# A change to a kernel

A Trainium2 kernel in Tile for eight cores. Each change is traced through the code before it is run; then its result is given, and at the end why.

## The inputs

From the reference program:

~~~python
kernel_name = 'mk_prb_d2_jaxref_r8_9c1601'
~~~

The reference program's inputs, by name, type and shape, before any split over the cores:

~~~text
L0_attn_hidden_states: bfloat16 [2, 1024, 256]
L0_attn_q_w: bfloat16 [256, 256]
L0_attn_q_b: bfloat16 [256]
L0_attn_k_w: bfloat16 [256, 256]
L0_attn_k_b: bfloat16 [256]
L0_attn_v_w: bfloat16 [256, 256]
L0_attn_v_b: bfloat16 [256]
L0_attn_o_w: bfloat16 [256, 256]
L0_attn_o_b: bfloat16 [256]
L0_ffn_W_up: bfloat16 [1024, 256]
L0_ffn_W_gate: bfloat16 [1024, 256]
L0_ffn_W_down: bfloat16 [256, 1024]
L1_attn_q_w: bfloat16 [256, 256]
L1_attn_k_w: bfloat16 [256, 256]
L1_attn_v_w: bfloat16 [256, 256]
L1_attn_q_b: bfloat16 [256]
L1_attn_k_b: bfloat16 [256]
L1_attn_v_b: bfloat16 [256]
L1_attn_out_w: bfloat16 [256, 256]
L1_attn_out_b: bfloat16 [256]
L1_ffn_SU_ug: bfloat16 [256]
L1_ffn_SU_dp: bfloat16 [1024]
L1_ffn_Wscale_ug: bfloat16 [2048]
L1_ffn_Wscale_dp: bfloat16 [256]
L1_ffn_W_up: bfloat16 [1024, 256]
L1_ffn_W_gate: bfloat16 [1024, 256]
L1_ffn_W_down: bfloat16 [256, 1024]
~~~

## The kernel

This version passes the check below.

~~~python
import ml_dtypes
import numpy as np
from concourse import mybir
import concourse.bass as bass
AF = mybir.ActivationFunctionType
OP = mybir.AluOpType
AX = mybir.AxisListType
BF = mybir.dt.bfloat16
F32 = mybir.dt.float32
ALL = ("core_a", "core_b", "hbm")
GROUPS = [list(range(8))]
def input_shard_spec():
    spec = {"L0_attn_hidden_states": ("core_a", ("core_b", "hbm"), None)}
    for n in ("L0_attn_q_w", "L0_attn_k_w", "L0_attn_v_w", "L0_attn_o_w",
              "L1_attn_q_w", "L1_attn_k_w", "L1_attn_v_w", "L1_attn_out_w",
              "L0_ffn_W_up", "L0_ffn_W_gate",
              "L1_ffn_W_up", "L1_ffn_W_gate", "L1_ffn_W_down"):
        spec[n] = (ALL, None)
    spec["L0_ffn_W_down"] = (None, ALL)
    spec["L1_ffn_Wscale_dp"] = (ALL,)
    return spec
def _hadamard(n):
    h = np.ones((1, 1), np.float32)
    while h.shape[0] < n:
        h = np.block([[h, h], [h, -h]])
    return h.astype(np.float32)
def kernel(tc, ins, outs):
    nc = tc.nc
    V, S, G, PE, SP = nc.vector, nc.scalar, nc.gpsimd, nc.tensor, nc.sync
    out = outs[0]
    of = out[:, :, :].flatten_outer_dims()
    p = np.arange(128)
    h128 = _hadamard(128)
    eye = np.eye(128, dtype=np.float32)
    blk = (p[:, None] // 16 == p[None, :] // 16).astype(np.float32)
    cst_a = nc.inline_tensor(np.concatenate([eye, -eye], 1).astype(ml_dtypes.bfloat16), name="cst_a")
    cst_b = nc.inline_tensor(np.concatenate([blk, h128, -h128], 1).astype(ml_dtypes.bfloat16), name="cst_b")
    inv = 1.0 / 10000.0 ** (np.arange(0, 16, 2, dtype=np.float32) / 16)
    ang = np.arange(1024, dtype=np.float32)[None, :] * inv[p % 8][:, None].astype(np.float32)
    sgn = np.where(p % 16 < 8, -1.0, 1.0)[:, None]
    rope = np.zeros((128, 4, 2, 256), np.float32)
    rope[:, :, 0, :] = np.cos(ang).reshape(128, 4, 256)
    rope[:, :, 1, :] = (np.sin(ang) * sgn).reshape(128, 4, 256)
    rope_d = nc.inline_tensor(rope.transpose(1, 0, 2, 3).copy(), name="rope_tab")
    ET = mybir.EngineType
    with tc.sbuf_pool(name="sb", bufs=1) as sb, \
            tc.manual_schedule(engines={ET.PE, ET.Activation, ET.DVE, ET.Pool, ET.SP}):
        def T(shape, dt, name):
            return sb.tile(shape, dt, name=name)
        def mm(o, l, r, first, last=False):
            PE.matmul(o, lhsT=l, rhs=r, start=first, stop=last, skip_group_check=True)
        def fl(ap):
            return ap.rearrange("p a b -> p (a b)")
        gshape = {"easum": [128, 8, 3], "e0": [128, 8, 8, 32], "e2u": [128, 8, 256], "e2g": [128, 8, 256],
                  "ekv": [128, 8, 34], "e2b": [128, 8, 256], "e1": [128, 12, 8, 32], "e3a": [128, 8, 512], "ek0": [128, 8, 256],
                  "ev": [128, 8, 512], "ek1": [128, 8, 256], "e3b": [128, 8, 256], "fin0": [128, 8, 256],
                  "fin1": [128, 8, 256]}
        gat = {n: T(sh, F32 if n in ("easum", "ekv") else BF, n) for n, sh in gshape.items()}
        cctx = tc.collective(replica_groups=GROUPS, shared_outs=[t[:] for t in gat.values()], sems=len(gat))
        cc = cctx.__enter__()
        gsem = dict(zip(gat, cc.sems))
        def bcast(n, src, pat="R p f -> S p R f"):
            cc.remote_dma_broadcast_einops(gat[n][:], src, remote_sem=gsem[n], repeat=pat)
            cc.wait_inc(gsem[n], 16, acquire=[gat[n][:]])
        u0 = T([128, 3, 256], BF, "u0")
        SP.dma_start(out=u0[:, 0, :], in_=ins["L0_ffn_W_up"][:, :])
        SP.dma_start(out=u0[:, 1, :], in_=ins["L0_ffn_W_gate"][:, :])
        SP.dma_start(out=u0[:, 2, :].rearrange("p (t e) -> p t e", t=2),
                     in_=ins["L0_ffn_W_down"][:, :].rearrange("(t p) e -> p t e", p=128))
        ca = T([128, 256], BF, "ca")
        SP.dma_start(out=ca[:], in_=cst_a[:, :])
        wn0 = T([128, 256], BF, "wn0")
        x = T([128, 2, 256], BF, "x")
        SP.dma_start(out=x[:], in_=ins["L0_attn_hidden_states"][0, :, :].rearrange("(t p) d -> p t d", p=128))
        for i, n in enumerate(("q", "k", "v", "o")):
            (SP, SP, G, G)[i].dma_start(out=wn0[32 * i:32 * i + 32, :], in_=ins[f"L0_attn_{n}_w"][:, :])
        cbm = T([128, 384], BF, "cbm")
        ident, nident = ca[:, 0:128], ca[:, 128:256]
        mask, had, nhad = cbm[:, 0:128], cbm[:, 128:256], cbm[:, 256:384]
        rowb = T([128, 8, 256], BF, "rowb")
        V.memset(rowb[:], 0.0)
        rows = {}
        for i, n in enumerate(("L0_attn_k_b", "L0_attn_v_b", "L0_attn_q_b", "L0_attn_o_b", "L1_attn_k_b",
                               "L1_attn_v_b", "L1_attn_q_b", "L1_attn_out_b")):
            rows[n] = rowb[:, i, :]
        def row_dma(n):
            SP.dma_start(out=rows[n][0:1, :], in_=ins[n][:].unsqueeze(0))
        wn1 = T([128, 256], BF, "wn1")
        for i, n in enumerate(("q", "k", "v", "out")):
            SP.dma_start(out=wn1[32 * i:32 * i + 32, :], in_=ins[f"L1_attn_{n}_w"][:, :])
        for n in ("L0_attn_k_b", "L0_attn_v_b", "L0_attn_q_b"):
            row_dma(n)
        pid_g = G.partition_id()
        brA = T([12, 128], BF, "brA")
        wsc = ins["L1_ffn_Wscale_ug"][:].rearrange("(a r p) -> a r p", a=2, r=8)
        G.dma_start(out=brA[0:2, :].unsqueeze(1), in_=wsc[:, bass.ds(pid_g, 1), :])
        u1 = T([128, 2, 256], BF, "u1")
        SP.dma_start(out=cbm[:], in_=cst_b[:, :])
        SP.dma_start(out=brA[2:4, :], in_=ins["L1_ffn_SU_ug"][:].rearrange("(t p) -> t p", t=2))
        SP.dma_start(out=brA[4:12, :], in_=ins["L1_ffn_SU_dp"][:].rearrange("(t p) -> t p", t=8))
        SP.dma_start(out=u1[:, 0, :], in_=ins["L1_ffn_W_up"][:, :])
        SP.dma_start(out=u1[:, 1, :], in_=ins["L1_ffn_W_gate"][:, :])
        for n in ("L0_attn_o_b", "L1_attn_k_b", "L1_attn_q_b", "L1_attn_v_b"):
            row_dma(n)
        pid_sp = SP.partition_id()
        cs = T([128, 2, 256], F32, "cs")
        pos = SP.snap(pid_sp % 4)
        SP.dma_start(out=cs[:].unsqueeze(0).rearrange("a p b c -> p a b c"),
                     in_=rope_d[bass.ds(pos, 1), :, :, :].rearrange("a p b c -> p a b c"))
        d1 = T([32, 1024], BF, "d1")
        SP.dma_start(out=d1[:], in_=ins["L1_ffn_W_down"][:, :])
        dsc = T([32, 1], BF, "dsc")
        SP.dma_start(out=dsc[:], in_=ins["L1_ffn_Wscale_dp"][:].unsqueeze(1))
        row_dma("L1_attn_out_b")
        wrm = T([128, 512], BF, "wrm")
        V.memset(wrm[:], 0.0)
        ones = T([128, 256], BF, "ones")
        V.memset(ones[:], 0.0)
        V.memset(ones[0:1, :], 1.0)
        rsw = T([128, 2, 256], BF, "rsw")
        V.memset(rsw[:], 0.0)
        onesf = T([128, 128], F32, "onesf")
        V.memset(onesf[:], 1.0)
        pwr = T([128, 2], F32, "pwr")
        V.memset(pwr[:], -0.5)
        epsc = T([128, 1], F32, "epsc")
        V.memset(epsc[:], 1e-6)
        va = T([128, 2, 2, 130], BF, "va")
        V.memset(va[:, :, :, 128:130], 1.0)
        pid_v = V.partition_id()
        b4 = V.snap((pid_v // 4) * 4)
        dum = T([128, 1], F32, "dum")
        S.activation(dum[:], epsc[:], AF.Exp)
        psa = tc.psum_pool(name="psa", bufs=1)
        pa = psa.__enter__()
        nps = [0]
        def PS(bank, shape, dt, name):
            nps[0] += 1
            return pa.tile(shape, dt, name=name, tag=f"p{nps[0]}", bufs=1, offset=2048 * bank)
        def warm(n, cols=512):
            w = PS(7, [128, 512], F32, "w")
            for _ in range(n):
                mm(w[:, 0:cols], wrm[:, 0:128], wrm[:, 0:cols], True, True)
        asum = T([128, 3], F32, "asum")
        ajunk = T([128, 3, 256], BF, "ajunk")
        for i in range(3):
            S.activation(ajunk[:, i, :], u0[:, i, :], AF.Abs, accum_out=asum[:, i:i + 1])
        easum = gat["easum"]
        bcast("easum", asum[:])
        def ln_stats(src, tag):
            mv = T([128, 2, 2], F32, f"mv{tag}")
            ve = T([128, 2], F32, f"ve{tag}")
            rs = T([128, 2], F32, f"rs{tag}")
            for t in range(2):
                st = T([128, 6], F32, f"st{tag}{t}")
                V.bn_stats(out=st[:], in_=src[:, t, :])
                V.bn_aggr(out=mv[:, t, :], in_=st[:])
                V.tensor_scalar(ve[:, t:t + 1], mv[:, t, 1:2], 1e-5, None, OP.add)
                G.tensor_tensor(rs[:, t:t + 1], ve[:, t:t + 1], pwr[:, 0:1], OP.pow)
            return mv, rs
        def ln_apply(src, mv, rs, tag):
            xn = T([128, 2, 256], BF, f"xn{tag}")
            xt = T([128, 2, 256], BF, f"xt{tag}")
            pt = [PS((3, 4)[kt], [128, 2, 128], BF, f"pt{tag}{kt}") for kt in range(2)]
            for t in range(2):
                V.tensor_scalar(xn[:, t, :], src[:, t, :], mv[:, t, 0:1], rs[:, t:t + 1], OP.subtract, OP.mult)
                for kt in range(2):
                    PE.transpose(pt[kt][:, t, :], xn[:, t, 128 * kt:128 * kt + 128], ident)
            S.copy(xt[:, 0, :], fl(pt[0][:]))
            V.tensor_copy(xt[:, 1, :], fl(pt[1][:]))
            return xt
        warm(8)
        pw0 = PS(0, [128, 2, 128], BF, "pw0")
        for kt in range(2):
            PE.transpose(pw0[:, kt, :], wn0[:, 128 * kt:128 * kt + 128], ident)
        wt0 = T([128, 256], BF, "wt0")
        S.copy(wt0[:], fl(pw0[:]))
        e0 = gat["e0"]
        bcast("e0", wt0[:].rearrange("p (a c) -> p a c", c=32), "R p a c -> S p a R c")
        e0v = e0[:].rearrange("p (k m) r c -> p k m (r c)", k=2)
        mv0, rs0 = ln_stats(x, "0")
        pas = PS(1, [128, 24], F32, "pas")
        mm(pas[:], onesf[:], fl(easum[:]), True, True)
        warm(5)
        tsum = T([128, 3], F32, "tsum")
        V.tensor_reduce(tsum[:], pas[:].rearrange("p (r c) -> p c r", c=3), AX.X, OP.add)
        scl = T([128, 3], F32, "scl")
        V.tensor_scalar(scl[:], tsum[:], 1.0 / 262144.0, 1e-8, OP.mult, OP.add)
        thr = T([128, 2, 3], F32, "thr")
        V.tensor_scalar(thr[:, 0, :], scl[:], 0.5, None, OP.mult)
        V.tensor_scalar(thr[:, 1, :], scl[:], -0.5, None, OP.mult)
        hs0 = thr[:, 0, 0:1]
        tq = T([128, 3, 2, 256], BF, "tq")
        wt2 = T([128, 3, 256], BF, "wt2")
        def quant(i, bank):
            V.tensor_scalar(tq[:, i, 0, :], u0[:, i, :], thr[:, 0, i:i + 1], None, OP.is_gt)
            V.tensor_scalar(tq[:, i, 1, :], u0[:, i, :], thr[:, 1, i:i + 1], None, OP.is_lt)
            pw2 = PS(bank, [128, 2, 128], F32, "pw2")
            for h in range(2):
                mm(pw2[:, h, :], tq[:, i, 0, 128 * h:128 * h + 128], ident, h == 0)
                mm(pw2[:, h, :], tq[:, i, 1, 128 * h:128 * h + 128], nident, False, True)
            S.copy(wt2[:, i, :], fl(pw2[:]))
            bcast(("e2u", "e2g", "e2b")[i], wt2[:, i, :])
        quant(0, 2)
        xt0 = ln_apply(x, mv0, rs0, "0")
        quant(1, 5)
        e2 = [gat["e2u"][:].rearrange("p r (k c) -> p r k c", k=2), gat["e2g"][:].rearrange("p r (k c) -> p r k c", k=2)]
        e2b = gat["e2b"]
        vb = T([128, 8, 16, 32], BF, "vb")
        V.memset(vb[:, :, :, 16:32], 0.0)
        V.memset(vb[:, :, :, 16:17], 1.0)
        pw1 = PS(0, [128, 2, 128], BF, "pw1")
        for kt in range(2):
            PE.transpose(pw1[:, kt, :], wn1[:, 128 * kt:128 * kt + 128], ident)
        wt1 = T([128, 2, 192], BF, "wt1")
        S.copy(wt1[:, :, 0:128], pw1[:])
        wsrc = pw1[:, :, 0:64].rearrange("p k (g a d) -> p k g a d", a=2, d=8)
        wsv = wt1[:, :, 128:192].rearrange("p k (g a d) -> p k g a d", a=2, d=8)
        for a in range(2):
            S.copy(wsv[:, :, :, a, :], wsrc[:, :, :, 1 - a, :])
        e1 = gat["e1"]
        e1v = e1[:].rearrange("p (k m) r c -> p k m (r c)", k=2)
        warm(2)
        h0 = T([128, 8, 256], BF, "h0")
        th = T([128, 4, 512], BF, "th")
        ta = T([128, 4, 512], BF, "ta")
        gg = T([128, 4, 512], BF, "gg")
        def ffn0_mm(i, fp, bank):
            pf = PS(bank, [128, 2, 256], F32, "pf")
            for f in range(2):
                for kt in range(2):
                    mm(pf[:, f, :], e2[i][:, 2 * fp + f, kt, :], xt0[:, kt, :], kt == 0 and f == 0, kt == 1)
            return pf
        def ffn0_up(fp, bank):
            pf = ffn0_mm(0, fp, bank)
            S.activation(th[:, fp, :], fl(pf[:]), AF.Tanh, scale=hs0)
            V.scalar_tensor_tensor(ta[:, fp, :], th[:, fp, :], 1.0, fl(pf[:]), OP.add, OP.mult)
        def ffn0_gate(fp, bank, eng):
            pf = ffn0_mm(1, fp, bank)
            S.activation(gg[:, fp, :], fl(pf[:]), AF.Copy, scale=cprod[:])
            eng.tensor_tensor(fl(h0[:, 2 * fp:2 * fp + 2, :]), ta[:, fp, :], gg[:, fp, :], OP.mult)
        pk = [PS((1, 5)[t], [128, 256], F32, f"pk{t}") for t in range(2)]
        pv0 = PS(3, [128, 2, 256], F32, "pv0")
        mk = T([128, 2, 256], F32, "mk")
        kp = T([128, 2, 256], BF, "kp")
        for t in range(2):
            mm(pk[t][:], ones[:, 0:128], rows["L0_attn_k_b"], True)
            for kt in range(2):
                mm(pk[t][:], xt0[:, kt, 128 * t:128 * t + 128], e0v[:, kt, 1, :], False, kt == 1)
            S.activation(mk[:, t, :], pk[t][:], AF.Relu, scale=-1.0)
            S.activation(mk[:, t, :], mk[:, t, :], AF.Exp, scale=-1.0)
            V.scalar_tensor_tensor(kp[:, t, :], pk[t][:], 0.0, mk[:, t, :], OP.max, OP.add)
        for t in range(2):
            mm(pv0[:, t, :], ones[:, 0:128], rows["L0_attn_v_b"], t == 0)
            for kt in range(2):
                mm(pv0[:, t, :], xt0[:, kt, 128 * t:128 * t + 128], e0v[:, kt, 2, :], False, kt == 1)
        S.copy(va[:, :, :, 0:128], pv0[:].rearrange("p t (m c) -> p t m c", m=2))
        ffn0_up(0, 2)
        pc = PS(1, [128, 2, 130], F32, "pc")
        for t in range(2):
            for m in range(2):
                mm(pc[:, m, :], kp[:, t, 128 * m:128 * m + 128], va[:, t, m, :], m == 0 and t == 0, t == 1)
        kvm = T([128, 2, 128], F32, "kvm")
        V.tensor_tensor(kvm[:], pc[:, :, 0:128], mask.unsqueeze(1).to_broadcast([128, 2, 128]), OP.mult)
        kvs = T([128, 2, 17], F32, "kvs")
        V.tensor_copy(kvs[:, :, 16:17], pc[:, :, 128:129])
        V.tensor_reduce(kvs[:, :, 0:16], kvm[:].rearrange("p m (h e) -> p m e h", h=8), AX.X, OP.add)
        ekv = gat["ekv"]
        bcast("ekv", fl(kvs[:]))
        ffn0_up(1, 0)
        cprod = T([128, 1], F32, "cprod")
        V.tensor_scalar(cprod[:], scl[:, 0:1], scl[:, 1:2], scl[:, 2:3], OP.mult, OP.mult)
        V.tensor_scalar(cprod[:], cprod[:], 0.5, None, OP.mult)
        pq = PS(4, [128, 2, 256], F32, "pq")
        for m in range(2):
            mm(pq[:, m, :], rows["L0_attn_q_b"][:, 128 * m:128 * m + 128], ones[:, :], m == 0)
            for kt in range(2):
                mm(pq[:, m, :], e0v[:, kt, 0, 128 * m:128 * m + 128], xt0[:, kt, :], False, kt == 1)
        mq = T([128, 2, 256], F32, "mq")
        qp = T([128, 2, 256], BF, "qp")
        S.activation(mq[:], pq[:], AF.Relu, scale=-1.0)
        S.activation(mq[:], mq[:], AF.Exp, scale=-1.0)
        V.scalar_tensor_tensor(fl(qp[:]), fl(pq[:]), 0.0, fl(mq[:]), OP.max, OP.add)
        ffn0_up(2, 5)
        quant(2, 7)
        bcast("e1", wt1[:].rearrange("p a (m c) -> p (a m) c", c=32), "R p a c -> S p a R c")
        kvt = T([128, 34], F32, "kvt")
        V.tensor_reduce(kvt[:], ekv[:, bass.ds(b4, 4), :].rearrange("p r f -> p f r"), AX.X, OP.add)
        kvtv = kvt[:].rearrange("p (m f) -> p m f", m=2)
        kbd = T([128, 2, 136], BF, "kbd")
        maskv = mask.rearrange("p (h e) -> p h e", h=8)
        for m in range(2):
            V.tensor_scalar(kbd[:, m, 128:136], maskv[:, :, 0], kvtv[:, m, 16:17], None, OP.mult)
            V.tensor_tensor(kbd[:, m, 0:128].rearrange("p (h e) -> p h e", h=8), maskv,
                            kvtv[:, m, 0:16].unsqueeze(1).to_broadcast([128, 8, 16]), OP.mult)
        ffn0_gate(0, 2, G)
        ffn0_up(3, 3)
        an = T([128, 2, 256], BF, "an")
        rz0 = T([128, 2, 2, 8], F32, "rz0")
        pn = []
        for t in range(2):
            pn.append(PS((1, 4)[t], [128, 2, 136], F32, f"pn{t}"))
            for m in range(2):
                mm(pn[t][:, m, :], qp[:, m, 128 * t:128 * t + 128], kbd[:, m, :], m == 0, True)
        ffn0_gate(1, 0, G)
        for t in range(2):
            V.tensor_scalar(rz0[:, t, :, :], pn[t][:, :, 128:136], 1e-6, None, OP.add)
        for t in range(2):
            V.reciprocal(rz0[:, t, :, :], rz0[:, t, :, :])
        for t in range(2):
            for m in range(2):
                V.tensor_tensor(an[:, t, 128 * m:128 * m + 128].rearrange("p (h e) -> p h e", h=8),
                                pn[t][:, m, 0:128].rearrange("p (h e) -> p h e", h=8),
                                rz0[:, t, m, :].unsqueeze(2).to_broadcast([128, 8, 16]), OP.mult)
        ffn0_gate(2, 2, V)
        y0 = PS(6, [128, 2, 256], F32, "y0")
        for t in range(2):
            mm(y0[:, t, :], ones[:, 0:128], rows["L0_attn_o_b"], t == 0)
            mm(y0[:, t, :], ident, x[:, t, :], False)
        pat = PS(1, [128, 2, 256], BF, "pat")
        for t in range(2):
            for m in range(2):
                PE.transpose(pat[:, m, 128 * t:128 * t + 128], an[:, t, 128 * m:128 * m + 128], ident)
        ffn0_gate(3, 5, V)
        at0 = T([128, 2, 256], BF, "at0")
        S.copy(at0[:], pat[:])
        for f in range(4):
            for t in range(2):
                mm(y0[:, t, :], h0[:, f, 128 * t:128 * t + 128], e2b[:, f, :], False)
        for t in range(2):
            for m in range(2):
                mm(y0[:, t, :], at0[:, m, 128 * t:128 * t + 128], e0v[:, m, 3, :], False)
        for f in range(4, 8):
            for t in range(2):
                mm(y0[:, t, :], h0[:, f, 128 * t:128 * t + 128], e2b[:, f, :], False, f == 7)
        pcb = PS(7, [128, 12], BF, "pcb")
        PE.transpose(pcb[:], brA[:], ident[0:12, 0:12])
        cb = T([128, 12], F32, "cb")
        S.copy(cb[:], pcb[:])
        su_ug, su_dp = cb[:, 2:4], cb[:, 4:12]
        du = T([128, 2, 128], BF, "du")
        for i in range(2):
            G.tensor_scalar(du[:, i, :], ident, cb[:, i:i + 1], (1.0 / 32.0, 1.0 / 16.0)[i], OP.mult, OP.mult)
        for i, n in enumerate(("L1_attn_k_b", "L1_attn_q_b")):
            for a in range(2):
                G.tensor_copy(rsw[0:1, i, :].rearrange("p (g a d) -> p g a d", a=2, d=8)[:, :, a, :],
                              rows[n][0:1, :].rearrange("p (g a d) -> p g a d", a=2, d=8)[:, :, 1 - a, :])
        par = T([128, 2], F32, "par")
        pm = mask.rearrange("p (a b) -> p a b", b=32)
        mv1, rs1 = ln_stats(y0, "1")
        for e in range(2):
            V.tensor_reduce(par[:, e:e + 1], pm[:, :, 16 * e:16 * e + 1].rearrange("p a b -> p (a b)"), AX.X, OP.max)
        pu1 = PS(0, [128, 4, 128], F32, "pu1")
        for i in range(2):
            for kt in range(2):
                mm(pu1[:, 2 * i + kt, :], u1[:, i, 128 * kt:128 * kt + 128], du[:, i, :], i == 0 and kt == 0, True)
        ut = T([128, 4, 128], BF, "ut")
        S.copy(ut[:], pu1[:])
        utv = ut[:].rearrange("p (i k) c -> p i k c", i=2)
        ph1 = PS(2, [128, 2, 2, 128], F32, "ph1")
        for k2 in range(2):
            for kt in range(2):
                mm(ph1[:, :, k2, :], nhad if (k2 == 1 and kt == 1) else had, utv[:, :, kt, :], k2 == 0 and kt == 0, kt == 1)
        wt3 = T([128, 2, 2, 128], BF, "wt3")
        for k2 in range(2):
            S.activation(wt3[:, :, k2, :], ph1[:, :, k2, :], AF.Copy, scale=su_ug[:, k2:k2 + 1])
        e3a = gat["e3a"]
        e3av = e3a[:].rearrange("p r (i k c) -> p r i k c", i=2, k=2)
        bcast("e3a", wt3[:].rearrange("p a b c -> p (a b c)"))
        x1 = T([128, 2, 256], F32, "x1")
        warm(4)
        xt1 = ln_apply(y0, mv1, rs1, "1")
        kT = T([128, 2, 256], BF, "kT")
        qT = T([128, 2, 256], BF, "qT")
        ek = [gat["ek0"], gat["ek1"]]
        ev = gat["ev"]
        def proj(pp, mi, n, m):
            bs = (rows[n], rsw[:, 1 - mi, :])
            for j, mm_ in enumerate((mi, mi + 4)):
                mm(pp[:, j, :], bs[j][:, 128 * m:128 * m + 128], ones[:, :], j == 0)
                for kt in range(2):
                    mm(pp[:, j, :], e1v[:, kt, mm_, 128 * m:128 * m + 128], xt1[:, kt, :], False, kt == 1)
        def ropes(dst, pp, m):
            ra = sb.tile([128, 2, 256], F32, name="ra", tag="ra", bufs=2)
            V.tensor_tensor(ra[:], pp[:], cs[:], OP.mult)
            V.tensor_tensor(dst[:, m, :], ra[:, 0, :], ra[:, 1, :], OP.add)
        qm = T([128, 2, 2, 2, 128], BF, "qm")
        def qmask(m):
            for e in range(2):
                V.tensor_scalar(qm[:, m, :, e, :], qT[:, m, :].rearrange("p (t c) -> p t c", t=2), par[:, e:e + 1], None, OP.mult)
        S.copy(x1[:], y0[:])
        pk0 = PS(0, [128, 2, 256], F32, "pk0")
        proj(pk0, 1, "L1_attn_k_b", 0)
        ropes(kT, pk0, 0)
        bcast("ek0", kT[:, 0, :])
        pv = PS(1, [128, 2, 256], F32, "pv")
        for t in range(2):
            mm(pv[:, t, :], ones[:, 0:128], rows["L1_attn_v_b"], t == 0)
            for kt in range(2):
                mm(pv[:, t, :], xt1[:, kt, 128 * t:128 * t + 128], e1v[:, kt, 2, :], False, kt == 1)
        vn = T([128, 2, 256], BF, "vn")
        S.copy(vn[:], pv[:])
        ev = gat["ev"]
        bcast("ev", fl(vn[:]))
        pq0 = PS(2, [128, 2, 256], F32, "pq0")
        proj(pq0, 0, "L1_attn_q_b", 0)
        ropes(qT, pq0, 0)
        qmask(0)
        h1 = T([128, 8, 256], BF, "h1")
        th1 = T([128, 8, 256], BF, "th1")
        gt1 = T([128, 8, 256], BF, "gt1")
        pgs = []
        def ffn1_gate(h, bank):
            pf = PS(bank, [128, 2, 256], F32, "pg")
            for f in range(2):
                for kt in range(2):
                    mm(pf[:, f, :], e3av[:, 2 * h + f, 1, kt, :], xt1[:, kt, :], kt == 0 and f == 0, kt == 1)
            S.activation(fl(th1[:, 2 * h:2 * h + 2, :]), fl(pf[:]), AF.Tanh, scale=0.5)
            pgs.append(pf)
        def ffn1_silu(h):
            V.scalar_tensor_tensor(fl(gt1[:, 2 * h:2 * h + 2, :]), fl(th1[:, 2 * h:2 * h + 2, :]), 1.0, fl(pgs[h][:]), OP.add, OP.mult)
        kb = [T([128, 4, 2, 128], BF, f"kb{m}") for m in range(2)]
        def kcopy(m):
            V.tensor_copy(kb[m][:].rearrange("p r t c -> p r (t c)"), ek[m][:, bass.ds(b4, 4), :])
        def vcopy():
            for t in range(2):
                V.tensor_copy(vb[:].rearrange("p (r t) h c -> p r t h c", t=2)[:, :, t, :, 0:16],
                              ev[:, bass.ds(b4, 4), 256 * t:256 * t + 256].rearrange("p r (h c) -> p r h c", h=16))
        ffn1_gate(0, 3)
        ffn1_gate(1, 6)
        ffn1_silu(0)
        kcopy(0)
        ffn1_silu(1)
        pk1 = PS(4, [128, 2, 256], F32, "pk1")
        proj(pk1, 1, "L1_attn_k_b", 1)
        ffn1_gate(2, 5)
        ffn1_gate(3, 7)
        ropes(kT, pk1, 1)
        bcast("ek1", kT[:, 1, :])
        y1 = None
        pus = [None] * 4
        def ffn1_up(f):
            h = f // 2
            if f % 2 == 0:
                pus[h] = PS(7, [128, 2, 256], F32, "pu")
            for kt in range(2):
                mm(pus[h][:, f % 2, :], e3av[:, f, 0, kt, :], xt1[:, kt, :], kt == 0 and f % 2 == 0, kt == 1)
            if f % 2 == 1:
                V.tensor_tensor(h1[:, 2 * h:2 * h + 2, :], gt1[:, 2 * h:2 * h + 2, :], pus[h][:], OP.mult)
        dt_ = T([128, 256], BF, "dt_")
        def down_weights():
            dscf = T([32, 1], F32, "dscf")
            V.tensor_scalar(dscf[:], dsc[:], 1.0 / 32.0, None, OP.mult)
            d1s = T([32, 1024], BF, "d1s")
            V.tensor_scalar(d1s[:], d1[:], dscf[:], None, OP.mult)
            pd1 = PS(7, [128, 8, 32], BF, "pd1")
            for t in range(8):
                PE.transpose(pd1[:, t, :], d1s[:, 128 * t:128 * t + 128], ident[0:32, 0:32])
            V.tensor_copy(dt_[:], fl(pd1[:]))
        def down_hadamard():
            ph2 = PS(7, [128, 256], F32, "ph2")
            mm(ph2[:], had, dt_[:], True, True)
            wa = T([128, 256], F32, "wa")
            wb = T([128, 256], F32, "wb")
            V.tensor_copy(wa[:], ph2[:])
            src, dst = wa, wb
            for g in (1, 2, 4):
                sv = src[:].rearrange("p (a b c) -> p a b c", b=2, c=32 * g)
                dv = dst[:].rearrange("p (a b c) -> p a b c", b=2, c=32 * g)
                V.tensor_tensor(dv[:, :, 0, :], sv[:, :, 0, :], sv[:, :, 1, :], OP.add)
                V.tensor_tensor(dv[:, :, 1, :], sv[:, :, 0, :], sv[:, :, 1, :], OP.subtract)
                src, dst = dst, src
            wt4 = T([128, 8, 32], BF, "wt4")
            V.tensor_tensor(wt4[:], src[:].rearrange("p (t c) -> p t c", t=8),
                            su_dp.unsqueeze(2).to_broadcast([128, 8, 32]), OP.mult)
            bcast("e3b", fl(wt4[:]))
        e3b = gat["e3b"]
        e3bv = e3b[:].rearrange("p r (t c) -> p r t c", t=8)
        def ffn1_down(i):
            nonlocal y1
            if i == 0:
                y1 = PS(6, [128, 2, 256], F32, "y1")
                for t in range(2):
                    mm(y1[:, t, :], ones[:, 0:128], rows["L1_attn_out_b"], t == 0)
                return
            f = i - 1
            for t in range(2):
                mm(y1[:, t, :], h1[:, f, 128 * t:128 * t + 128], e3bv[:, :, f, :], False)
        pq1 = [None]
        def q1(j):
            if j == 0:
                pq1[0] = PS(7, [128, 2, 256], F32, "pq1")
            bs = (rows["L1_attn_q_b"], rsw[:, 1, :])
            mm(pq1[0][:, j, :], bs[j][:, 128:256], ones[:, :], j == 0)
            for kt in range(2):
                mm(pq1[0][:, j, :], e1v[:, kt, 4 * j, 128:256], xt1[:, kt, :], False, kt == 1)
            if j == 1:
                ropes(qT, pq1[0], 1)
                qmask(1)
                kcopy(1)
        fin = [gat["fin0"], gat["fin1"]]
        chunks = [(qt, m, jp, kp2) for qt in range(2) for m in range(2) for jp in range(2) for kp2 in range(4)]
        prs = [None] * 32
        po = {}
        def scores(ci):
            qt, m, jp, kp2 = chunks[ci]
            s = PS(2 * (ci % 2), [128, 2, 2, 256], F32, "s")
            for kt in range(2):
                for j in range(2):
                    r0 = 32 * (2 * jp + j)
                    mm(s[:, j, kt, :], kb[m][r0:r0 + 32, kp2, kt, :],
                       qm[r0:r0 + 32, m, qt, :, :].rearrange("p a b -> p (a b)"), kt == 0, True)
            prs[ci] = sb.tile([128, 2, 2, 2, 128], BF, name="pr", tag="pr", bufs=7)
            S.activation(prs[ci][:].rearrange("p a b c d -> p (a b c d)"),
                         s[:].rearrange("p a b c -> p (a b c)"), AF.Exp, scale=0.25)
        def values(ci):
            qt, m, jp, kp2 = chunks[ci]
            if jp == 0 and kp2 == 0:
                po[qt, m] = PS(4 + m, [128, 2, 128], F32, "po")
            for kt in range(2):
                for j in range(2):
                    for e in range(2):
                        c = 2 * j + e
                        mm(po[qt, m][32 * c:32 * c + 32, jp, :], vb[:, 2 * kp2 + kt, 8 * m + 4 * jp + c, :],
                           prs[ci][:, j, kt, e, :], jp == 0 and kp2 == 0 and kt == 0, kp2 == 3 and kt == 1)
        ost = {}
        def norm_a(qt, m):
            o = T([128, 2, 128], BF, f"oT{qt}{m}")
            (S.copy if qt == 1 and m == 1 else V.tensor_copy)(o[:], po[qt, m][:])
            ost[qt, m] = o
        def norm_b(qt, m):
            pt = PS(4 + m, [128, 2, 4, 32], BF, "pto")
            for g in range(2):
                PE.transpose(pt[:, g, :, :].rearrange("p a b -> p (a b)"), ost[qt, m][:, g, :], ident)
            rz = T([128, 2, 4], F32, f"rz{qt}{m}")
            V.reciprocal(rz[:], pt[:, :, :, 16])
            on = T([128, 2, 4, 16], BF, f"on{qt}{m}")
            V.tensor_tensor(on[:], pt[:, :, :, 0:16], rz[:].unsqueeze(3).to_broadcast([128, 2, 4, 16]), OP.mult)
            ost[qt, m] = on
        def norm_c(qt, m):
            pt = PS(4 + m, [128, 128], BF, "ptc")
            PE.transpose(pt[:], ost[qt, m][:].rearrange("p a b c -> p (a b c)"), ident)
            ot = T([128, 128], BF, f"ot{qt}{m}")
            V.tensor_copy(ot[:], pt[:])
            ost[qt, m] = ot
        def norm_d(qt, m):
            mm(y1[:, qt, :], ost[qt, m][:], e1v[:, m, 3, :], False, m == 1)
        def store(qt):
            res = T([128, 256], BF, f"res{qt}")
            V.tensor_tensor(res[:], y1[:, qt, :], x1[:, qt, :], OP.add)
            bcast(f"fin{qt}", res[:])
            SP.dma_start(out=of.rearrange("(r t p) d -> t p r d", t=2, p=128)[qt], in_=fin[qt][:])
        side = {i: [] for i in range(32)}
        side[1].append(lambda: ffn1_silu(2))
        side[2].append(lambda: ffn1_silu(3))
        side[3].append(lambda: q1(0))
        side[4].append(lambda: q1(1))
        for f in range(8):
            side[5 + f].append(lambda f=f: ffn1_up(f))
        side[14].append(down_weights)
        side[15].append(down_hadamard)
        for i in range(9):
            side[18 + i].append(lambda i=i: ffn1_down(i))
        LAG = 4
        for k, (qt, m) in enumerate(((0, 0), (0, 1), (1, 0))):
            c0 = 8 * k + 7 + LAG
            for d, fn in ((0, norm_a), (1, norm_b), (2, norm_c)):
                side[c0 + d].append(lambda fn=fn, qt=qt, m=m: fn(qt, m))
        side[27] += [lambda: norm_d(0, 0), lambda: norm_d(0, 1), lambda: store(0)]
        side[29].append(lambda: norm_d(1, 0))
        for ci in range(32):
            scores(ci)
            if ci == 3:
                vcopy()
            if ci >= LAG:
                values(ci - LAG)
            for fn in side[ci]:
                fn()
        for ci in range(32 - LAG, 32):
            values(ci)
        for fn in (norm_a, norm_b, norm_c, norm_d):
            fn(1, 1)
        store(1)
        psa.__exit__(None, None, None)
        cctx.__exit__(None, None, None)
~~~

## The check

Each version is built for the chip and then run in the instruction-level simulator with its race detector on. The run must end, and the outputs must be finite and agree with the reference within bounds. A version can fail by a data race, a semaphore race, a deadlock, NaN or inf, wrong values, a read of memory that it has not written, or a refusal by the build. The simulator fills memory that was never written with NaN and refuses most reads of bytes that still belong to an earlier tile. Tile gives a tile its slot at its first write; tiles of one tag take their slots in the order in which the code first writes them, while other ready work may be reordered; a deadlock over slots is found when the kernel is built.

## Change 1, to the kernel above

~~~diff
--- before.py
+++ after.py
@@ -90,11 +90,8 @@
             SP.dma_start(out=wn1[32 * i:32 * i + 32, :], in_=ins[f"L1_attn_{n}_w"][:, :])
         for n in ("L0_attn_k_b", "L0_attn_v_b", "L0_attn_q_b"):
             row_dma(n)
-        pid_g = G.partition_id()
+        u1 = T([128, 2, 256], BF, "u1")
         brA = T([12, 128], BF, "brA")
-        wsc = ins["L1_ffn_Wscale_ug"][:].rearrange("(a r p) -> a r p", a=2, r=8)
-        G.dma_start(out=brA[0:2, :].unsqueeze(1), in_=wsc[:, bass.ds(pid_g, 1), :])
-        u1 = T([128, 2, 256], BF, "u1")
         SP.dma_start(out=cbm[:], in_=cst_b[:, :])
         SP.dma_start(out=brA[2:4, :], in_=ins["L1_ffn_SU_ug"][:].rearrange("(t p) -> t p", t=2))
         SP.dma_start(out=brA[4:12, :], in_=ins["L1_ffn_SU_dp"][:].rearrange("(t p) -> t p", t=8))
@@ -204,11 +201,15 @@
         quant(0, 2)
         xt0 = ln_apply(x, mv0, rs0, "0")
         quant(1, 5)
+        quant(2, 1)
+        vb = T([128, 8, 16, 32], BF, "vb")
+        G.memset(vb[:, :, :, 16:32], 0.0)
+        G.memset(vb[:, :, :, 16:17], 1.0)
+        pid_g = G.partition_id()
+        wsc = ins["L1_ffn_Wscale_ug"][:].rearrange("(a r p) -> a r p", a=2, r=8)
+        G.dma_start(out=brA[0:2, :].unsqueeze(1), in_=wsc[:, bass.ds(pid_g, 1), :])
         e2 = [gat["e2u"][:].rearrange("p r (k c) -> p r k c", k=2), gat["e2g"][:].rearrange("p r (k c) -> p r k c", k=2)]
         e2b = gat["e2b"]
-        vb = T([128, 8, 16, 32], BF, "vb")
-        V.memset(vb[:, :, :, 16:32], 0.0)
-        V.memset(vb[:, :, :, 16:17], 1.0)
         pw1 = PS(0, [128, 2, 128], BF, "pw1")
         for kt in range(2):
             PE.transpose(pw1[:, kt, :], wn1[:, 128 * kt:128 * kt + 128], ident)
@@ -282,57 +283,7 @@
         S.activation(mq[:], mq[:], AF.Exp, scale=-1.0)
         V.scalar_tensor_tensor(fl(qp[:]), fl(pq[:]), 0.0, fl(mq[:]), OP.max, OP.add)
         ffn0_up(2, 5)
-        quant(2, 7)
         bcast("e1", wt1[:].rearrange("p a (m c) -> p (a m) c", c=32), "R p a c -> S p a R c")
-        kvt = T([128, 34], F32, "kvt")
-        V.tensor_reduce(kvt[:], ekv[:, bass.ds(b4, 4), :].rearrange("p r f -> p f r"), AX.X, OP.add)
-        kvtv = kvt[:].rearrange("p (m f) -> p m f", m=2)
-        kbd = T([128, 2, 136], BF, "kbd")
-        maskv = mask.rearrange("p (h e) -> p h e", h=8)
-        for m in range(2):
-            V.tensor_scalar(kbd[:, m, 128:136], maskv[:, :, 0], kvtv[:, m, 16:17], None, OP.mult)
-            V.tensor_tensor(kbd[:, m, 0:128].rearrange("p (h e) -> p h e", h=8), maskv,
-                            kvtv[:, m, 0:16].unsqueeze(1).to_broadcast([128, 8, 16]), OP.mult)
-        ffn0_gate(0, 2, G)
-        ffn0_up(3, 3)
-        an = T([128, 2, 256], BF, "an")
-        rz0 = T([128, 2, 2, 8], F32, "rz0")
-        pn = []
-        for t in range(2):
-            pn.append(PS((1, 4)[t], [128, 2, 136], F32, f"pn{t}"))
-            for m in range(2):
-                mm(pn[t][:, m, :], qp[:, m, 128 * t:128 * t + 128], kbd[:, m, :], m == 0, True)
-        ffn0_gate(1, 0, G)
-        for t in range(2):
-            V.tensor_scalar(rz0[:, t, :, :], pn[t][:, :, 128:136], 1e-6, None, OP.add)
-        for t in range(2):
-            V.reciprocal(rz0[:, t, :, :], rz0[:, t, :, :])
-        for t in range(2):
-            for m in range(2):
-                V.tensor_tensor(an[:, t, 128 * m:128 * m + 128].rearrange("p (h e) -> p h e", h=8),
-                                pn[t][:, m, 0:128].rearrange("p (h e) -> p h e", h=8),
-                                rz0[:, t, m, :].unsqueeze(2).to_broadcast([128, 8, 16]), OP.mult)
-        ffn0_gate(2, 2, V)
-        y0 = PS(6, [128, 2, 256], F32, "y0")
-        for t in range(2):
-            mm(y0[:, t, :], ones[:, 0:128], rows["L0_attn_o_b"], t == 0)
-            mm(y0[:, t, :], ident, x[:, t, :], False)
-        pat = PS(1, [128, 2, 256], BF, "pat")
-        for t in range(2):
-            for m in range(2):
-                PE.transpose(pat[:, m, 128 * t:128 * t + 128], an[:, t, 128 * m:128 * m + 128], ident)
-        ffn0_gate(3, 5, V)
-        at0 = T([128, 2, 256], BF, "at0")
-        S.copy(at0[:], pat[:])
-        for f in range(4):
-            for t in range(2):
-                mm(y0[:, t, :], h0[:, f, 128 * t:128 * t + 128], e2b[:, f, :], False)
-        for t in range(2):
-            for m in range(2):
-                mm(y0[:, t, :], at0[:, m, 128 * t:128 * t + 128], e0v[:, m, 3, :], False)
-        for f in range(4, 8):
-            for t in range(2):
-                mm(y0[:, t, :], h0[:, f, 128 * t:128 * t + 128], e2b[:, f, :], False, f == 7)
         pcb = PS(7, [128, 12], BF, "pcb")
         PE.transpose(pcb[:], brA[:], ident[0:12, 0:12])
         cb = T([128, 12], F32, "cb")
@@ -345,18 +296,67 @@
             for a in range(2):
                 G.tensor_copy(rsw[0:1, i, :].rearrange("p (g a d) -> p g a d", a=2, d=8)[:, :, a, :],
                               rows[n][0:1, :].rearrange("p (g a d) -> p g a d", a=2, d=8)[:, :, 1 - a, :])
+        ffn0_up(3, 3)
+        ffn0_gate(0, 2, G)
+        ffn0_gate(1, 0, G)
+        kvt = T([128, 34], F32, "kvt")
+        V.tensor_reduce(kvt[:], ekv[:, bass.ds(b4, 4), :].rearrange("p r f -> p f r"), AX.X, OP.add)
+        kvtv = kvt[:].rearrange("p (m f) -> p m f", m=2)
+        kbd = T([128, 2, 136], BF, "kbd")
+        maskv = mask.rearrange("p (h e) -> p h e", h=8)
+        for m in range(2):
+            V.tensor_scalar(kbd[:, m, 128:136], maskv[:, :, 0], kvtv[:, m, 16:17], None, OP.mult)
+            V.tensor_tensor(kbd[:, m, 0:128].rearrange("p (h e) -> p h e", h=8), maskv,
+                            kvtv[:, m, 0:16].unsqueeze(1).to_broadcast([128, 8, 16]), OP.mult)
+        an = T([128, 2, 256], BF, "an")
+        rz0 = T([128, 2, 2, 8], F32, "rz0")
+        pn = []
+        for t in range(2):
+            pn.append(PS((1, 4)[t], [128, 2, 136], F32, f"pn{t}"))
+            for m in range(2):
+                mm(pn[t][:, m, :], qp[:, m, 128 * t:128 * t + 128], kbd[:, m, :], m == 0, True)
+        for t in range(2):
+            V.tensor_scalar(rz0[:, t, :, :], pn[t][:, :, 128:136], 1e-6, None, OP.add)
+        for t in range(2):
+            V.reciprocal(rz0[:, t, :, :], rz0[:, t, :, :])
+        for t in range(2):
+            for m in range(2):
+                V.tensor_tensor(an[:, t, 128 * m:128 * m + 128].rearrange("p (h e) -> p h e", h=8),
+                                pn[t][:, m, 0:128].rearrange("p (h e) -> p h e", h=8),
+                                rz0[:, t, m, :].unsqueeze(2).to_broadcast([128, 8, 16]), OP.mult)
+        ffn0_gate(2, 5, V)
+        ffn0_gate(3, 3, V)
+        y0 = PS(6, [128, 2, 256], F32, "y0")
+        for t in range(2):
+            mm(y0[:, t, :], ones[:, 0:128], rows["L0_attn_o_b"], t == 0)
+            mm(y0[:, t, :], ident, x[:, t, :], False)
+        pat = PS(1, [128, 2, 256], BF, "pat")
+        for t in range(2):
+            for m in range(2):
+                PE.transpose(pat[:, m, 128 * t:128 * t + 128], an[:, t, 128 * m:128 * m + 128], ident)
+        at0 = T([128, 2, 256], BF, "at0")
+        S.copy(at0[:], pat[:])
+        for f in range(4):
+            for t in range(2):
+                mm(y0[:, t, :], h0[:, f, 128 * t:128 * t + 128], e2b[:, f, :], False)
+        for t in range(2):
+            for m in range(2):
+                mm(y0[:, t, :], at0[:, m, 128 * t:128 * t + 128], e0v[:, m, 3, :], False)
+        pu1 = PS(0, [128, 4, 128], F32, "pu1")
+        for i in range(2):
+            for kt in range(2):
+                mm(pu1[:, 2 * i + kt, :], u1[:, i, 128 * kt:128 * kt + 128], du[:, i, :], i == 0 and kt == 0, True)
+        ut = T([128, 4, 128], BF, "ut")
+        S.copy(ut[:], pu1[:])
+        utv = ut[:].rearrange("p (i k) c -> p i k c", i=2)
+        for f in range(4, 8):
+            for t in range(2):
+                mm(y0[:, t, :], h0[:, f, 128 * t:128 * t + 128], e2b[:, f, :], False, f == 7)
         par = T([128, 2], F32, "par")
         pm = mask.rearrange("p (a b) -> p a b", b=32)
         mv1, rs1 = ln_stats(y0, "1")
         for e in range(2):
             V.tensor_reduce(par[:, e:e + 1], pm[:, :, 16 * e:16 * e + 1].rearrange("p a b -> p (a b)"), AX.X, OP.max)
-        pu1 = PS(0, [128, 4, 128], F32, "pu1")
-        for i in range(2):
-            for kt in range(2):
-                mm(pu1[:, 2 * i + kt, :], u1[:, i, 128 * kt:128 * kt + 128], du[:, i, :], i == 0 and kt == 0, True)
-        ut = T([128, 4, 128], BF, "ut")
-        S.copy(ut[:], pu1[:])
-        utv = ut[:].rearrange("p (i k) c -> p i k c", i=2)
         ph1 = PS(2, [128, 2, 2, 128], F32, "ph1")
         for k2 in range(2):
             for kt in range(2):
@@ -550,34 +550,36 @@
             V.tensor_tensor(res[:], y1[:, qt, :], x1[:, qt, :], OP.add)
             bcast(f"fin{qt}", res[:])
             SP.dma_start(out=of.rearrange("(r t p) d -> t p r d", t=2, p=128)[qt], in_=fin[qt][:])
-        side = {i: [] for i in range(32)}
-        side[1].append(lambda: ffn1_silu(2))
-        side[2].append(lambda: ffn1_silu(3))
-        side[3].append(lambda: q1(0))
-        side[4].append(lambda: q1(1))
+        side = {i: [] for i in range(34)}
+        side[0] += [lambda: ffn1_silu(2), lambda: ffn1_silu(3)]
+        side[1] += [lambda: q1(0), lambda: q1(1)]
+        side[3].append(down_weights)
+        side[5].append(down_hadamard)
         for f in range(8):
-            side[5 + f].append(lambda f=f: ffn1_up(f))
-        side[14].append(down_weights)
-        side[15].append(down_hadamard)
+            side[7 + 2 * (f // 2)].append(lambda f=f: ffn1_up(f))
         for i in range(9):
-            side[18 + i].append(lambda i=i: ffn1_down(i))
-        LAG = 4
+            side[17 + 2 * (i // 2)].append(lambda i=i: ffn1_down(i))
         for k, (qt, m) in enumerate(((0, 0), (0, 1), (1, 0))):
-            c0 = 8 * k + 7 + LAG
-            for d, fn in ((0, norm_a), (1, norm_b), (2, norm_c)):
+            c0 = 8 * k + 12
+            for d, fn in ((0, norm_a), (1, norm_b), (3, norm_c)):
                 side[c0 + d].append(lambda fn=fn, qt=qt, m=m: fn(qt, m))
-        side[27] += [lambda: norm_d(0, 0), lambda: norm_d(0, 1), lambda: store(0)]
-        side[29].append(lambda: norm_d(1, 0))
+        side[25] += [lambda: norm_d(0, 0), lambda: norm_d(0, 1), lambda: store(0)]
         for ci in range(32):
             scores(ci)
             if ci == 3:
                 vcopy()
-            if ci >= LAG:
-                values(ci - LAG)
+            if ci % 2 == 0 and ci >= 4:
+                if ci >= 6:
+                    values(ci - 5)
+                values(ci - 4)
             for fn in side[ci]:
                 fn()
-        for ci in range(32 - LAG, 32):
+            if ci % 2 == 1 and ci > 2:
+                warm(1, 256 if 7 <= ci <= 25 and ci != 15 else 512)
+        for ci in range(27, 32):
             values(ci)
+            if ci == 28:
+                norm_d(1, 0)
         for fn in (norm_a, norm_b, norm_c, norm_d):
             fn(1, 1)
         store(1)
~~~

### Trace

1. Hunks in the diff's order.
 - Prologue: `u1` is created before `brA`; the Pool load of `brA[0:2]` leaves this place.
 - After `quant(1, 5)`: `quant(2, 1)` now runs here (bank 1, `tq`/`wt2` index 2, semaphore of `e2b`). The `vb` memsets move from V to G. `pid_g`, `wsc` and the `brA[0:2]` load follow.
 - After `ffn0_up(2, 5)`: `quant(2, 7)` is gone. `kvt`, `kbd`, the gates and `y0` move below the `pcb`/`cb`/`du`/`rsw` code.
 - Reinserted block: up 3 in bank 3; gates 0 to 3 in banks 2, 0, 5, 3 (previously 2, 0, 2, 5). `pu1` (bank 0) and `ut` now sit between the `y0` matmuls.
 - Attention loop: new `side` table, values in pairs, `warm(1, ...)` in bank 7 at odd trips from 3, and `norm_d(1, 0)` in the tail.

2. `quant(2, 1)` reads `u0[:, 2, :]`, `thr` and the two identity slices, all produced above it. Does bank 1 still hold something needed? `pas` was there, and `V.tensor_reduce(tsum[:], pas[:]...)` precedes `thr`. The next tenant, `pk[0]`, comes after `S.copy(wt2[:, i, :], fl(pw2[:]))`. Its region is 2 x 128 fp32 = 1024 bytes, and only h == 0 starts the bank, so the h = 1 half overwrites on cleared bits and then adds. That is the accumulation rule on the Trainium skill's PSUM page.

3. Could the earlier `e2b` broadcast consume another broadcast's count? `bcast` uses `gsem[n]` and `gat[n]` by name, with one send and one wait of 16 per name. `e2b` is still called once per core, in the same program on all eight cores. Its source depends on `easum`, not on `ekv` or `e1`, so no wait points forward.

4. `G.memset(vb...)` writes SBUF, which Pool may do; PSUM is not involved. The two memsets overlap at column 16, and each Q7 core overwrites only its own partitions, as both cover all 128 alike. V later writes columns 0:16 in `vcopy`, so 0:32 is filled before `values(0)`. Tile tracks these accessors, so the engine change brings its own semaphores.

5. Who writes `brA` before `PE.transpose(pcb[:], brA[:], ...)`? SP writes rows 2:4 and 4:12, and G writes rows 0:2 with `pid_g` defined just above. All three lines precede the transpose in the code, giving 12 written rows. `u1` is loaded by SP after its new creation point. `pcb` in bank 7 follows only the warm tiles, since `quant(2, 7)` is gone.

6. Does the moved middle block read anything too soon? `du` needs `cb`, copied just before. `rsw` needs rows k and q, loaded in the prologue. Gates need `cprod`, set after `ffn0_up(1, 0)`. On G the order is `du`, `rsw`, gate 0, gate 1; `du` waits for S's `cb`, which waits for `pcb` and the Pool load issued earlier. No edge returns to a later G instruction. The G gates take SBUF `ta`, `gg` and `h0`, which are legal.

7. Banks by hand through that block:
 - Bank 3: `pv0` is copied to `va`, then up 3 is read by S and V, then gate 3, then `pt` of layer 1.
 - Bank 2: up 0, gate 0, `ph1`.
 - Bank 0: `pw1`, up 1, gate 1, `pu1`, `pk0`.
 - Bank 5: `pk[1]`, up 2, gate 2, later FFN1 gate 2.
 - Bank 1: `pc`, `pn0`, `pat`, `pv`. Bank 4: `pq`, `pn1`, `pt`.
 Every old tile's last reader is written before the next tile's first matmul.

8. Does `pu1` damage the open `y0` sum? Its `start` clears bank 0 only; `y0` is in bank 6. `du` and `u1` exist by then. `h0` 0..3 comes from gates 0 and 1, and 4..7 from gates 2 and 3, all before the `y0` FFN matmuls. `f == 7` closes both halves before `ln_stats(y0, "1")`.

9. Side table, start: trip 0 writes scores in banks 0 and 1, then `ffn1_silu(2)` and `(3)` free banks 5 and 7. Trip 1 scores use banks 2 and 3; bank 3 was freed by silu 0. Both `q1` calls then use bank 7 and fill `qm[:, 1]` and `kb[1]`, first used at chunk 8. Trip 3: `vcopy`, then `pd1` in bank 7, copied to `dt_`, then warm. Trip 5: `ph2` in bank 7, copied to `wa`, then warm.

10. Can a warm tile land inside an open `pus[h]`? Index `7 + 2 * (f // 2)` puts f = 0,1 on trip 7, 2,3 on 9, 4,5 on 11 and 6,7 on 13. Each pair allocates, fills and is read by V before that trip's warm. All bank 7 tenants therefore close within a trip.

11. Values coverage: trip 4 gives 0; trip 6 gives 1,2; trip 16 gives 11,12; trip 30 gives 25,26; the tail gives 27..31. Each of 32 appears once. With `pr` at 7 slots, chunk ci needs `values(ci - 7)` already issued. Before trip 7, values to 2 exist, 0 needed; before trip 8, to 2, 1 needed; before trip 30, to 24, 23 needed; before trip 31, to 26, 24 needed. The ring does not close on itself.

12. Norms: `norm_a(0,0)` at 12 follows `values(7)`; its b and c are at 13 and 15. Bank 4 is reopened by `values(16)` at trip 20. `norm_a(0,1)` at 20 follows `values(15)`, c is at 23, and bank 5 reopens with `values(24)` at trip 28. `norm_a(1,0)` at 28 follows `values(23)`, c at 31, d in the tail.

13. Is `y1` complete before `store(0)`? Down indices 0,1 fall on 17, then 19, 21, 23, and 8 (f = 7) on 25. That append precedes `side[25] += [...]`, so f = 7 runs before both `norm_d` and the store. `e3b` was broadcast at trip 5. `norm_d(1, 0)` and `norm_d(1, 1)` precede `store(1)`. V's read of half 0 against PE's later writes to half 1 in bank 6 is one tensor, which Tile serialises by bank.

14. Weighing: no bank, slot, count or first read is left open. The riskiest new access is the warm matmul in bank 7 beside `pus`, `pd1` and `ph2`; the index `7 + 2 * (f // 2)` and the readers inside the same trip close it. Next is the seven-slot `pr` ring under paired values, closed by the counts in step 11. The forecast is a pass, with some remainder for collective internals that the printed lines do not show.

Verdict before the run: it passes the check (chance of passing: 88 in 100).

### Result

The version passed the check.

## Why change 1 passed

A near version deadlocked:

~~~text
concourse.bass_interp.DeadlockException: Deadlock detected!
Tile pq1_621 (needed by I-622, InstMatmult from kernel.py::51) is waiting for a slot of tag 'p45' of pool 'psa' (bufs=1); live tiles on the bytes of that tag's free slots: pg_595.
If tiles on the same bytes must be live at the same time, give one of them other bytes, for example with offset= or a larger ring window.
Core 0, ins I-623, InstMatmult from kernel.py::51 deadlocked waiting for instruction I-622, InstMatmult from kernel.py::51 to start in instruction I-623
Core 0, ins I-624, InstMatmult from kernel.py::51 deadlocked waiting for instruction I-623, InstMatmult from kernel.py::51 to start in instruction I-624
[cut]
~~~

From that version to this one:

~~~diff
--- before.py
+++ after.py
@@ -552,6 +552,6 @@
             SP.dma_start(out=of.rearrange("(r t p) d -> t p r d", t=2, p=128)[qt], in_=fin[qt][:])
         side = {i: [] for i in range(34)}
-        side[1] += [lambda: q1(0), lambda: q1(1), lambda: ffn1_silu(2)]
-        side[2].append(lambda: ffn1_silu(3))
+        side[0] += [lambda: ffn1_silu(2), lambda: ffn1_silu(3)]
+        side[1] += [lambda: q1(0), lambda: q1(1)]
         side[3].append(down_weights)
         side[5].append(down_hadamard)
~~~

The place that could most easily have broken is bank 7 at the start of the attention loop. `ffn1_gate(3, 7)` puts its `pg` tile there, and its last reader is `ffn1_silu(3)` on V. `q1(0)` then opens `pq1` at the same bytes with `PS(7, [128, 2, 256], F32, "pq1")`.

The passing version has `side[0] += [lambda: ffn1_silu(2), lambda: ffn1_silu(3)]` and `side[1] += [lambda: q1(0), lambda: q1(1)]`, so V finishes with `pg` before `pq1` needs the bank and before V reaches the `ropes` of `q1(1)`.

The near version wrote `q1(0)` and `q1(1)` at trip 1 and `ffn1_silu(3)` at trip 2. Under `tc.manual_schedule` V keeps the written order. Its `ropes` waits for `pq1`, `pq1` waits for bank 7, and bank 7 waits for `ffn1_silu(3)`, which stands behind `ropes` on V. The message names this pair: `pq1_621` waits for a slot of tag `p45` while `pg_595` is live on its bytes. Only those `side` lines differ.

The deciding rule comes from the message and the code: with `bufs=1`, tiles at one `offset` cannot be live together, so under `tc.manual_schedule` the last read of the old one must be written ahead of anything on its own engine that depends on the new one. The simulator's pass settles nothing about a chip.

The trace in hindsight. The forecast was right. Step 9 decided it: it places `ffn1_silu(2)` and `(3)` at trip 0, has them free banks 5 and 7, and only then lets both `q1` calls use bank 7. Step 14 ranked the warm tile as the riskiest access; the near run shows that the `pg` to `pq1` handover was at least as tight, and step 9 had closed it. The pass agrees with the trip table for `pus` in step 10, the seven-slot `pr` counts in step 11 and the bank 4 and 5 handovers in step 12. It also settles, for the simulator, the remainder left for collective internals. No step rested on a left-out line.

To carry over. When side work is regrouped over the trips of a manually scheduled loop with PSUM tiles at fixed offsets, check for each new tile that the last reader of the bank's old tile is written before any instruction on that reader's engine that depends on the new tile.
